# A change to a kernel

A Trainium2 kernel in raw Bass. Each change is traced through the code before it is run; then its result is given, and at the end why.

## The inputs

From the reference program:

~~~python
kernel_name = 'mk_gnn_preln_d4_gnn_r32_a97d9e'
~~~

The reference program's inputs, by name, type and shape:

~~~text
x: float32 [50000, 128]
src: int32 [50000]
dst: int32 [50000]
edge_attr_128: float32 [50000, 128]
edge_attr_32: float32 [50000, 32]
edge_type_8: int32 [50000]
L0_gnn_W1: float32 [256, 128]
L0_gnn_b1: float32 [128]
L0_gnn_W2: float32 [128, 128]
L0_gnn_b2: float32 [128]
L1_gnn_Wk: float32 [128, 128]
L1_gnn_bk: float32 [128]
L1_gnn_Wv: float32 [128, 128]
L1_gnn_bv: float32 [128]
L1_gnn_Wo: float32 [128, 128]
L1_gnn_bo: float32 [128]
L1_gnn_bn1_g: float32 [128]
L1_gnn_bn1_b: float32 [128]
L1_gnn_W1: float32 [256, 128]
L1_gnn_b1: float32 [256]
L1_gnn_W2: float32 [128, 256]
L1_gnn_b2: float32 [128]
L1_gnn_bn2_g: float32 [128]
L1_gnn_bn2_b: float32 [128]
L2_gnn_W_node: float32 [128, 128]
L2_gnn_W_center_node: float32 [128, 128]
L2_gnn_W_concat_node: float32 [256, 128]
L2_gnn_W_edge: float32 [32, 128]
L2_gnn_ln_weight: float32 [128]
L2_gnn_ln_bias: float32 [128]
L3_gnn_weight: float32 [8, 128, 128]
L3_gnn_bias: float32 [128]
~~~

## The kernel

This version passes the check below. Parts that the changes do not touch are left out, as marked.

~~~python
from contextlib import ExitStack
import numpy as np
import concourse.bass as bass
from concourse import mybir
ALU = mybir.AluOpType
ACT = mybir.ActivationFunctionType
F32 = mybir.dt.float32
BF16 = mybir.dt.bfloat16
I32 = mybir.dt.int32
P = 128
D = 128
TILES = 4
ROWS = TILES * P
# ... lines 14 to 16 left out
EDGE_DIM = 32
EPS = 1e-5
SLOPE = (1.0 / 8.0 + 1.0 / 3.0) / 2.0
# ... lines 20 to 25 stand in the diff
ENDING = 2
def steps_of(rows):
    s = rows // ROWS + 1
    return max(PEEL + UNROLL, -(-(s - ENDING) // UNROLL) * UNROLL) + ENDING
class Sizes:
    def __init__(self, nodes, edges):
        self.nodes = nodes
        self.steps = steps_of(max(nodes, edges))
        self.rows = self.steps * ROWS
def run_steps(eng, body, steps, lag):
    for i in range(PEEL):
        body(i, i % UNROLL)
    with eng.Fori(PEEL, steps - ENDING - UNROLL + 1, UNROLL) as i:
        for u in range(UNROLL):
            body(i + u, u)
    for i in range(steps - ENDING, steps + lag):
        body(i, i % UNROLL)
def live(j, steps):
    return not isinstance(j, int) or 0 <= j < steps
def begun(j):
    return not isinstance(j, int) or j >= 0
def moved(j, u, dmas=1):
    return (j - u % SLOTS) * (16 * dmas // SLOTS) + 16 * dmas
def all_moved(steps, u, dmas=1):
    return len(range(u, steps, SLOTS)) * 16 * dmas
def at(slots, u):
    return slots[u % len(slots)]
def rows_of(table, i):
    return table.rearrange("(s p t) d -> s p (t d)", p=P, t=TILES)[bass.ds(i, 1), :, :].rearrange(
        "s p c -> (s p) c")
# ... lines 56 to 66 left out
def flat(tile):
    return tile[:, :, :].rearrange("p t c -> p (t c)")
def spread(cols, n):
    return cols.unsqueeze(2).broadcast_to([cols.shape[0], cols.shape[1], n])
class Phase:
# ... lines 72 to 75 left out
    def slots(self, n, name, shape, dt=F32):
        return [self.sb(f"{name}{u}", shape, dt) for u in range(n)]
# ... lines 78 to 81 left out
    def sem(self, name):
        self.sems.append(self.nc.alloc_semaphore(f"{self.name}_{name}"))
        return self.sems[-1]
    def dma_sems(self, name, n=SLOTS):
        return [self.sem(f"{name}{u}") for u in range(n)]
    def loaded(self, name, shape, dt=F32):
        return self.slots(4, name, shape, dt), self.dma_sems(name + "_in")
    def made(self, name, shape, n=2, dt=F32):
        return self.slots(n, name, shape, dt), self.sem(name + "_ready")
# ... lines 91 to 97 left out
class Norm:
# ... lines 99 to 106 left out
    def moments_of(self, dve, x, i, u):
# ... lines 108 to 113 left out
        dve.sem_inc(self.turn, 1)
# ... lines 115 to 123 left out
    def scale_of(self, dve, i, u, used, weight=None):
# ... lines 125 to 135 left out
        dve.scalar_tensor_tensor(at(self.shift, u)[:, :], at(self.moments, u)[:, :, 0], -1.0, at(self.rstd, u)[:, :],
                                 ALU.mult, ALU.mult).then_inc(self.shift_done, 1)
# ... lines 138 to 147 left out
        self.ident = tile("ident", [D, D])
# ... lines 149 to 178 left out
        self.ln_w_rep = tile("ln_w_rep", [P, TILES, D])
        self.ln_b_rep = tile("ln_b_rep", [P, TILES, D])
        self.place = tile("place", [P, TILES])
        self.dump_row = tile("dump_row", [P, TILES])
        self.place_row = tile("place_row", [P, ROWS])
# ... lines 184 to 199 left out
def prepare(nc, size, a, scratch, out, k):
    S = size.steps
    with Phase(nc, "prep") as ph:
# ... lines 203 to 221 left out
        zero = ph.sb("zero", [P, TILES * MEAN_COLS])
# ... lines 223 to 245 left out
        block = ph.ctx.enter_context(nc.Block())
        @block.sync
        def _(sp):
# ... lines 249 to 265 left out
            for tile, src in ((k.b2_rep, a["L0_b2"]), (k.ln_w_rep, a["L2_ln_w"]), (k.ln_b_rep, a["L2_ln_b"])):
# ... lines 267 to 274 left out
        def _(act):
            act.wait_ge(lists_in, 5 * 16)
            act.wait_ge(weights_in, 16 * (21 + 4 * TILES))
# ... lines 278 to 284 stand in the diff
        @block.gpsimd
        def _(pool):
            pool.memset(zero[:, :], 0.0).then_inc(zero_ready, 1)
            pool.memset(k.ident[:, :], 0.0).then_inc(consts, 1)
            pool.wait_ge(consts, 1)
            pool.affine_select(out=k.ident[:, :], in_=k.ident[:, :], compare_op=ALU.not_equal, fill=1.0, base=0,
                               pattern=[[-1, P]], channel_multiplier=1).then_inc(consts, 1)
            pool.memset(k.ones32[:, :], 1.0).then_inc(consts, 1)
            pool.memset(k.ones_row[:, :], 1.0).then_inc(consts, 1)
            pool.memset(k.eps[:, :], EPS).then_inc(consts, 1)
            pool.iota(offset_i[:, :, :], [[-HEAD_DIM, HEADS], [0, HEAD_DIM]], base=0, channel_multiplier=1
                      ).then_inc(consts, 1)
            pool.iota(place_i[:, :], [[P, TILES]], base=1, channel_multiplier=1).then_inc(consts, 1)
            pool.iota(place_row_i[:, :], [[1, ROWS]], base=1, channel_multiplier=0).then_inc(consts, 1)
            pool.iota(edge_i[:, :], [[1, ROWS]], base=0, channel_multiplier=ROWS).then_inc(consts, 1)
        @block.tensor
        def _(pe):
            pe.wait_ge(consts, 9)
            for n in range(2):
                pe.wait_ge(rel_sums_ready, 2 * n + 1)
                pe.transpose(ps_a[0:32, 1, 0:S], totals[:, n, :], k.ident[0:S, 0:S]).then_inc(flipped, 1)
                if n == 1:
                    pe.transpose(ps_a[0:32, 2, 0:S], totals[:, 2, :], k.ident[0:S, 0:S]).then_inc(flipped, 1)
                pe.wait_ge(rel_sums_ready, 2 * n + 2)
                if n == 0:
                    pe.transpose(ps_b[0:S, 0, 0:32], carried[:, 0, 0:S], k.ident[0:32, 0:32]).then_inc(flipped, 1)
                else:
                    pe.transpose(ps_b[0:S, 1, 0:32], carried[:, 1, 0:S], k.ident[0:32, 0:32]).then_inc(flipped, 1)
                    pe.transpose(ps_b[0:S, 2, 0:32], carried[:, 2, 1:S + 1], k.ident[0:32, 0:32]).then_inc(flipped, 1)
# ... lines 314 to 323 left out
        def _(dve):
# ... lines 325 to 357 left out
            dve.sem_inc(rel_sums_ready, 1)
# ... lines 359 to 362 left out
            dve.sem_inc(rel_sums_ready, 1)
# ... lines 364 to 376 left out
            dve.sem_inc(rel_sums_ready, 1)
# ... lines 378 to 384 left out
            dve.sem_inc(rel_sums_ready, 1)
# ... lines 386 to 388 left out
            for r in range(RELS):
                done(dve.tensor_scalar(work[:, :], starts[:, r, :], carry[:, 1, r:r + 1], -FAR, ALU.max, ALU.add))
                done(dve.scalar_tensor_tensor(work2[:, :], ends[:, r, :], carry[:, 2, r:r + 1], work[:, :],
                                              ALU.min, ALU.subtract))
                done(dve.scalar_tensor_tensor(work2[:, :], raw[:, 3, :], float(r), work2[:, :], ALU.is_equal,
                                              ALU.mult))
                done(dve.tensor_tensor(inv_rel[:, :], inv_rel[:, :], work2[:, :], ALU.add))
            done(dve.reciprocal(inv_rel[:, :], inv_rel[:, :]))
            done(dve.tensor_scalar(inv_deg[:, :], inv_deg[:, :], carry[:, 1, RELS:RELS + 1], None, ALU.max))
            dve.tensor_scalar(first_at[:, :], inv_deg[:, :], 1.0, None, ALU.add)
            done(dve.scalar_tensor_tensor(inv_deg[:, :], edge_at[:, :], 1.0, inv_deg[:, :], ALU.add, ALU.subtract))
            done(dve.reciprocal(inv_deg[:, :], inv_deg[:, :]))
            dve.sem_inc(rel_sums_ready, 1)
# ... lines 402 to 409 left out
            dve.tensor_tensor(k.w2_plus_one[:, :], w2[:, :], k.ident[:, :], ALU.add)
            dve.sem_inc(tables_done, 1)
def gather(pool, tile, table, idx, col, sem):
    for t in range(TILES):
        pool.indirect_dma_start(out=tile[:, t, :], out_offset=None, in_=table,
                                in_offset=bass.IndirectOffsetOnAxis(ap=idx[:, col + t:col + t + 1], axis=0)
                                ).then_inc(sem, 16)
def scatter(pool, table, tile, idx, bound, sem):
    for t in range(TILES):
# ... lines 419 to 426 stand in the diff
    S = size.steps
    with Phase(nc, "e0") as ph:
        idx, idx_in = ph.loaded("idx", [P, 2 * TILES], I32)
        edge, edge_in = ph.loaded("edge", [D, ROWS])
        col, col_in = ph.loaded("col", [1, 2, ROWS], BF16)
        row, row_in = ph.loaded("row", [P, 4 * TILES], I32)
        x, x_in = ph.loaded("x", [P, TILES, D])
        h, h_ready = ph.made("h", [P, TILES, D])
        ht, ht_ready = ph.made("ht", [D, TILES, P])
        msg, msg_ready = ph.made("msg", [D, ROWS])
        run, run_ready = ph.made("run", [D, ROWS])
        res, res_ready = ph.made("res", [P, TILES, MEAN_COLS], 4)
        edge32, edge32_in = ph.loaded("edge32", [EDGE_DIM, ROWS])
        gate, gate_ready = ph.made("gate", [P, TILES, D], 4)
        gate_done, gate_out = ph.sem("gate_done"), ph.dma_sems("gate_out")
        zero, zero_ready = ph.sb("zero", [P, ROWS]), ph.sem("zero_ready")
        zeroed = ph.dma_sems("zeroed")
        scattered = ph.dma_sems("scattered")
        pool_turn = ph.sem("pool_turn")
# ... lines 446 to 449 left out
        block = ph.ctx.enter_context(nc.Block())
        @block.sync
        def _(sp):
            def body(i, u):
                if live(i, S):
                    if begun(i - 4):
                        sp.wait_ge(at(x_in, u), moved(i - 4, u, TILES))
                    sp.dma_start(at(idx, u)[:, :], idx_of(a, i)).then_inc(at(idx_in, u), 16)
# ... lines 458 to 471 left out
                if live(i, S):
                    sp.dma_start(rows_of(scratch["at_first"], i), zero[:, :]).then_inc(at(zeroed, u), 16)
            sp.wait_ge(zero_ready, 1)
            run_steps(sp, body, S, 1)
            for u in range(SLOTS):
                sp.wait_ge(zeroed[u], all_moved(S, u))
        @block.gpsimd
        def _(pool):
            def body(i, u):
                if live(i, S):
                    pool.wait_ge(at(idx_in, u), moved(i, u))
                    if begun(i - 4):
                        pool.wait_ge(h_ready, i - 3)
                    pool.sem_inc(pool_turn, 1)
                    gather(pool, at(x, u), a["x"], at(idx, u), 0, at(x_in, u))
                j = i - 4
                if live(j, S):
                    pool.wait_ge(res_ready, j + 1)
                    pool.sem_inc(pool_turn, 1)
                    scatter(pool, scratch["mean"], at(res, u), at(row, u), size.rows - 1, at(scattered, u))
            run_steps(pool, body, S, 4)
            for u in range(SLOTS):
                pool.wait_ge(scattered[u], all_moved(S, u, TILES))
        @block.vector
        def _(dve):
            dve.memset(zero[:, :], 0.0).then_inc(zero_ready, 1)
            def body(i, u):
# ... lines 499 to 514 left out
                if live(j, S):
# ... lines 516 to 522 left out
                    dve.tensor_tensor_scan(at(run, u - 1)[:, :], flat(at(ps_k, u - 1)), at(msg, u - 1)[:, :], before,
                                           ALU.mult, ALU.add).then_inc(run_ready, 1)
            run_steps(dve, body, S, 2)
        @block.scalar
        def _(act):
            def body(i, u):
                j = i - 1
                if live(j, S):
                    act.wait_ge(gate_ready, j + 1)
                    act.dma_start(rows_of(scratch["gate"], j), flat(at(gate, u - 1))).then_inc(at(gate_out, u - 1), 16)
# ... lines 533 to 551 left out
            for u in range(SLOTS):
                act.wait_ge(gate_out[u], all_moved(S, u))
# ... lines 554 to 594 left out
def mean_nodes(nc, size, a, scratch, k):
    S = size.steps
    with Phase(nc, "n0") as ph:
# ... lines 598 to 607 left out
        zero, zero_ready, zeroed = ph.sb("zero", [P, ROWS]), ph.sem("zero_ready"), ph.sem("zeroed")
        pool_turn = ph.sem("pool_turn")
        norm = Norm(ph, "norm")
        block = ph.ctx.enter_context(nc.Block())
        @block.sync
        def _(sp):
            def body(i, u):
                if live(i, S):
                    if begun(i - 4):
                        sp.wait_ge(biased_ready, i - 3)
                    sp.dma_start(flat(at(mean, u)), rows_of(scratch["mean"], i)).then_inc(at(mean_in, u), 16)
                    if begun(i - 4):
                        sp.wait_ge(x1_ready, i - 3)
                    sp.dma_start(flat(at(x, u)), rows_of(a["x"], i)).then_inc(at(x_in, u), 16)
            run_steps(sp, body, S, 0)
        @block.gpsimd
        def _(pool):
            def body(i, u):
                j = i - 1
                if live(j, S):
                    pool.wait_ge(first_edge_ready, j + 1)
                    pool.wait_ge(h1_ready, j + 1)
                    pool.sem_inc(pool_turn, 1)
                    scatter(pool, scratch["at_first"], at(h1, u - 1), at(first_edge, u - 1), size.rows - 1,
                            at(scattered, u - 1))
            run_steps(pool, body, S, 1)
            for u in range(SLOTS):
                pool.wait_ge(scattered[u], all_moved(S, u, TILES))
        @block.vector
        def _(dve):
            dve.memset(zero[:, :], 0.0).then_inc(zero_ready, 1)
            def body(i, u):
                if live(i, S):
# ... lines 641 to 651 left out
                    dve.scalar_tensor_tensor(at(first_edge, u)[:, :], place, -1.0, at(absent, u)[:, :], ALU.add,
                                             ALU.add).then_inc(first_edge_ready, 1)
# ... lines 654 to 657 left out
                if live(i, S):
# ... lines 659 to 661 left out
                    dve.scalar_tensor_tensor(at(leaky, u)[:, :, :], at(biased, u)[:, :, :], SLOPE,
                                             at(biased, u)[:, :, :], ALU.mult, ALU.max).then_inc(leaky_ready, 1)
# ... lines 664 to 675 left out
        def _(act):
            def body(i, u):
                j = i - 1
                if live(j, S):
# ... lines 680 to 685 left out
                    act.dma_start(rows_of(scratch["x1"], j), flat(at(x1, u - 1))).then_inc(at(x1_out, u - 1), 16)
                if live(i, S):
                    norm.std_of(act, k, i, u)
                if live(i - 2, S):
                    act.wait_ge(h1_ready, i - 1)
                    act.dma_start(rows_of(scratch["h1"], i - 2), flat(at(h1, u - 2))).then_inc(at(h1_out, u - 2), 16)
                    act.dma_start(rows_of(scratch["att"], i - 2), zero[:, :]).then_inc(zeroed, 16)
            act.wait_ge(zero_ready, 1)
            run_steps(act, body, S, 2)
            for u in range(SLOTS):
                act.wait_ge(x1_out[u], all_moved(S, u))
                act.wait_ge(h1_out[u], all_moved(S, u))
            act.wait_ge(zeroed, 16 * S)
def attention_edges(nc, size, a, scratch, k):
    S = size.steps
    with Phase(nc, "e1") as ph:
        idx, idx_in = ph.loaded("idx", [P, 2 * TILES], I32)
# ... lines 703 to 723 left out
        res, res_ready = ph.made("res", [P, TILES, D], 4)
        zero, zero_ready = ph.sb("zero", [P, ROWS]), ph.sem("zero_ready")
# ... lines 726 to 728 left out
        pool_turn, top_carried = ph.sem("pool_turn"), ph.sem("top_carried")
# ... lines 730 to 732 left out
        ps_hs, ps_hd, ps_k, ps_v, ps_r, ps_f, ps_s = (ph.ps(n) for n in ("hs", "hd", "k", "v", "r", "f", "s"))
        ps_d = ph.ps("d")
        block = ph.ctx.enter_context(nc.Block())
        @block.sync
        def _(sp):
            def body(i, u):
                if live(i, S):
# ... lines 740 to 743 left out
                    if begun(i - 4):
                        sp.wait_ge(at(hs_in, u), moved(i - 4, u, TILES))
                    sp.dma_start(at(idx, u)[:, :], idx_of(a, i)).then_inc(at(idx_in, u), 16)
# ... lines 747 to 753 stand in the diff
                    if begun(j - 4):
                        sp.wait_ge(at(scattered, u - 3), moved(j - 4, u - 3, TILES))
                    sp.dma_start(at(row, u - 3)[:, :], row_values_of(scratch, j)).then_inc(at(row_in, u - 3), 16)
            sp.wait_ge(zero_ready, 1)
            run_steps(sp, body, S, 3)
            for u in range(SLOTS):
                sp.wait_ge(zeroed[u], all_moved(S, u))
        @block.gpsimd
        def _(pool):
            def body(i, u):
                if live(i, S):
                    pool.wait_ge(at(idx_in, u), moved(i, u))
                    if begun(i - 4):
                        pool.wait_ge(hs_turned, i - 3)
                    pool.sem_inc(pool_turn, 1)
                    gather(pool, at(hs, u), scratch["h1"], at(idx, u), 0, at(hs_in, u))
                j = i - 5
                if live(j, S):
                    pool.wait_ge(at(row_in, u - 5), moved(j, u - 5))
                    pool.wait_ge(res_ready, j + 1)
                    pool.sem_inc(pool_turn, 1)
                    scatter(pool, scratch["att"], at(res, u - 5), at(row, u - 5), size.rows - 1, at(scattered, u - 5))
            run_steps(pool, body, S, 5)
            for u in range(SLOTS):
                pool.wait_ge(scattered[u], all_moved(S, u, TILES))
        @block.vector
        def _(dve):
            dve.memset(zero[:, :], 0.0).then_inc(zero_ready, 1)
            dve.memset(minus_low[:, :], -LOW).then_inc(minus_low_ready, 1)
            dve.memset(top[0][:, 0:1], 0.0).then_inc(top_carried, 1)
            def body(i, u):
# ... lines 785 to 794 left out
                if live(j, S):
# ... lines 796 to 806 left out
                    dve.tensor_tensor(at(pv, u)[:, :], at(v, u - 2)[:, :], e[:, 0, :], ALU.mult).then_inc(pv_ready, 1)
# ... lines 808 to 856 left out
                if live(i, S):
# ... lines 858 to 861 left out
                    dve.scalar_tensor_tensor(at(kq, u)[:, :], flat(ps_k), k.bk[:, :], at(hdt, u)[:, :], ALU.add,
                                             ALU.mult).then_inc(kq_ready, 1)
            run_steps(dve, body, S, 3)
        @block.scalar
        def _(act):
            act.wait_ge(minus_low_ready, 1)
            def body(i, u):
# ... lines 869 to 889 left out
                if live(j, S):
# ... lines 891 to 893 left out
                    act.activation(at(res, u - 4)[:, :, :], ps_r[:, :, :], ACT.Copy).then_inc(res_ready, 1)
# ... lines 895 to 973 left out
def attention_nodes(nc, size, scratch, k):
    S = size.steps
    with Phase(nc, "n1") as ph:
# ... lines 977 to 983 left out
        block = ph.ctx.enter_context(nc.Block())
        @block.sync
        def _(sp):
            def body(i, u):
                if live(i, S):
                    if begun(i - 4):
                        sp.wait_ge(total_ready, i - 3)
                    sp.dma_start(flat(at(h1, u)), rows_of(scratch["h1"], i)).then_inc(at(h1_in, u), 16)
                    sp.dma_start(flat(at(att, u)), rows_of(scratch["att"], i)).then_inc(at(att_in, u), 16)
            run_steps(sp, body, S, 0)
        @block.vector
        def _(dve):
            def body(i, u):
                if live(i, S):
                    dve.wait_ge(at(h1_in, u), moved(i, u))
                    dve.wait_ge(at(att_in, u), moved(i, u))
                    if begun(i - 2):
                        dve.wait_ge(turned, i - 1)
                    dve.tensor_tensor(at(total, u)[:, :, :], at(h1, u)[:, :, :], at(att, u)[:, :, :], ALU.add
                                      ).then_inc(total_ready, 1)
                j = i - 1
                if live(j, S):
                    cols = valid_columns(size, at(tt, u - 1), j)
                    if cols is not None:
                        dve.wait_ge(tt_ready, j + 1)
                        dve.bn_stats(k.bn_stats1[:, bass.ds(j, 1), :].rearrange("p a c -> p (a c)"), cols
                                     ).then_inc(stats_done, 1)
            run_steps(dve, body, S, 1)
        @block.tensor
        def _(pe):
            def body(i, u):
                if live(i, S):
                    pe.wait_ge(total_ready, i + 1)
                    if begun(i - 2):
                        pe.wait_ge(tt_ready, i - 1)
                    for t in range(TILES):
                        ins = pe.transpose(at(ps_t, u)[:, t, :], at(total, u)[:, t, :], k.ident[:, :])
                    ins.then_inc(turned, 1)
            run_steps(pe, body, S, 0)
        @block.scalar
        def _(act):
            def body(i, u):
                if live(i, S):
                    act.wait_ge(turned, i + 1)
                    if begun(i - 4):
                        act.wait_ge(at(tt_out, u), moved(i - 4, u))
                    if begun(i - 4):
                        act.wait_ge(stats_done, i - 3)
                    act.activation(at(tt, u)[:, :, :], at(ps_t, u)[:, :, :], ACT.Identity, bias=k.bo[:, :]
                                   ).then_inc(tt_ready, 1)
                j = i - 1
                if live(j, S):
                    act.wait_ge(tt_ready, j + 1)
                    act.dma_start(cols_of(scratch["tt"], j), flat(at(tt, u - 1))).then_inc(at(tt_out, u - 1), 16)
            run_steps(act, body, S, 1)
            for u in range(SLOTS):
                act.wait_ge(tt_out[u], all_moved(S, u))
class BatchNorm:
# ... lines 1042 to 1046 left out
    def vector(self, dve):
# ... lines 1048 to 1054 left out
        dve.tensor_tensor(self.shift[:, :], self.mv[:, 0:1], self.scale[:, :], ALU.mult).then_inc(self.step, 1)
# ... lines 1056 to 1062 left out
def feed_forward(nc, size, scratch, k):
    S = size.steps
    with Phase(nc, "ff") as ph:
# ... lines 1066 to 1074 left out
        block = ph.ctx.enter_context(nc.Block())
        @block.sync
        def _(sp):
            def body(i, u):
                if live(i, S):
                    if begun(i - 4):
                        sp.wait_ge(hb_ready, i - 3)
                    sp.dma_start(at(tt, u)[:, :], cols_of(scratch["tt"], i)).then_inc(at(tt_in, u), 16)
                j = i - 4
                if live(j, S):
                    sp.wait_ge(ut_ready, j + 1)
                    sp.dma_start(cols_of(scratch["ut"], j), flat(at(ut, u))).then_inc(at(ut_out, u), 16)
            run_steps(sp, body, S, 4)
            for u in range(SLOTS):
                sp.wait_ge(ut_out[u], all_moved(S, u))
# ... lines 1090 to 1132 left out
        def _(dve):
            bn.vector(dve)
            def body(i, u):
                j = i - 2
                if live(j, S):
                    dve.wait_ge(down_done, j + 1)
                    if begun(j - 4):
                        dve.wait_ge(at(ut_out, u - 2), moved(j - 4, u - 2))
                    if begun(j - 4):
                        dve.wait_ge(stats_done, j - 3)
                    dve.scalar_tensor_tensor(at(ut, u - 2)[:, :, :], at(ps_u, u)[:, :, :], k.ff_b2[:, :],
                                             at(hb, u - 2)[:, :, :], ALU.add, ALU.add).then_inc(ut_ready, 1)
                    cols = valid_columns(size, at(ut, u - 2), j)
                    if cols is not None:
                        dve.wait_ge(ut_ready, j + 1)
                        dve.bn_stats(k.bn_stats2[:, bass.ds(j, 1), :].rearrange("p a c -> p (a c)"), cols
                                     ).then_inc(stats_done, 1)
            run_steps(dve, body, S, 2)
def second_norm_nodes(nc, size, scratch, k):
    S = size.steps
    with Phase(nc, "n3") as ph:
# ... lines 1154 to 1156 left out
        x2, x2_ready = ph.made("x2", [P, TILES, D], 4)
# ... lines 1158 to 1160 left out
        pool_turn = ph.sem("pool_turn")
# ... lines 1162 to 1168 left out
        block = ph.ctx.enter_context(nc.Block())
        @block.sync
        def _(sp):
            def body(i, u):
                if live(i, S):
                    if begun(i - 4):
                        sp.wait_ge(vt_ready, i - 3)
                    sp.dma_start(at(ut, u)[:, :], cols_of(scratch["ut"], i)).then_inc(at(ut_in, u), 16)
                    if begun(i - 4):
                        sp.wait_ge(x2_ready, i - 3)
                    sp.dma_start(flat(at(x1, u)), rows_of(scratch["x1"], i)).then_inc(at(x1_in, u), 16)
                j = i - 5
                if live(j, S):
                    sp.wait_ge(own_ready, j + 1)
                    sp.dma_start(rows_of(scratch["sum"][0:size.rows, :], j), flat(at(own, u - 5))
                                 ).then_inc(at(own_out, u - 5), 16)
            run_steps(sp, body, S, 5)
            for u in range(SLOTS):
                sp.wait_ge(own_out[u], all_moved(S, u))
        @block.gpsimd
        def _(pool):
            def body(i, u):
                j = i - 3
                if live(j, S):
                    pool.wait_ge(first_edge_ready, j + 1)
                    pool.wait_ge(h2_ready, j + 1)
                    pool.sem_inc(pool_turn, 1)
                    scatter(pool, scratch["at_first"], at(h2, u - 3), at(first_edge, u - 3), size.rows - 1,
                            at(scattered, u - 3))
            run_steps(pool, body, S, 3)
            for u in range(SLOTS):
                pool.wait_ge(scattered[u], all_moved(S, u, TILES))
        @block.scalar
        def _(act):
            bn.scalar(act, k)
            def body(i, u):
# ... lines 1205 to 1217 left out
                if live(j, S):
                    act.wait_ge(x2_ready, j + 1)
                    act.dma_start(rows_of(scratch["x2"], j), flat(at(x2, u - 2))).then_inc(at(x2_out, u - 2), 16)
# ... lines 1221 to 1224 left out
                    norm.apply(act, at(h2, u - 2), at(x2, u - 2), ACT.Relu, j, u - 2).then_inc(h2_ready, 1)
# ... lines 1226 to 1229 left out
            for u in range(SLOTS):
                act.wait_ge(x2_out[u], all_moved(S, u))
# ... lines 1232 to 1260 left out
        def _(dve):
            bn.vector(dve)
            def body(i, u):
# ... lines 1264 to 1266 left out
                if live(j, S):
# ... lines 1268 to 1273 left out
                    dve.tensor_tensor(at(x2, u - 1)[:, :, :], at(ps_v, u - 1)[:, :, :], at(x1, u - 1)[:, :, :],
                                      ALU.add).then_inc(x2_ready, 1)
# ... lines 1276 to 1281 left out
                    norm.moments_of(dve, at(x2, u - 1), j, u - 1)
# ... lines 1283 to 1289 left out
def gated_edges(nc, size, a, scratch, k):
    S = size.steps
    with Phase(nc, "e2") as ph:
        idx, idx_in = ph.loaded("idx", [P, 2 * TILES], I32)
        gate, gate_in = ph.loaded("gate", [P, TILES, D])
        keys, keys_in = ph.loaded("keys", [P, ROWS], I32)
        col, col_in = ph.loaded("col", [1, 2, ROWS], BF16)
        hd, hd_in = ph.loaded("hd", [P, TILES, D])
        keep, keep_ready = ph.made("keep", [D, ROWS])
# ... lines 1299 to 1306 stand in the diff
        shift, shift_ready = ph.made("shift", [P, TILES])
# ... lines 1308 to 1314 stand in the diff
        keep_spread = ph.sem("keep_spread")
        ps_s, ps_r = ph.banks("s"), ph.banks("r")
        ps_t, ps_f, ps_p = (ph.ps(n) for n in ("t", "f", "p"))
        block = ph.ctx.enter_context(nc.Block())
        @block.sync
        def _(sp):
            def body(i, u):
                if live(i, S):
# ... lines 1323 to 1331 left out
                    sp.dma_start(at(idx, u)[:, :], idx_of(a, i)).then_inc(at(idx_in, u), 16)
                    if begun(i - 4):
                        sp.wait_ge(msg_ready, i - 3)
                    sp.dma_start(flat(at(gate, u)), rows_of(scratch["gate"], i)).then_inc(at(gate_in, u), 16)
                    if begun(i - 4):
                        sp.wait_ge(same_ready, i - 3)
                    sp.dma_start(at(keys, u)[:, :], a["src_lin"][bass.ds(i, 1), :].rearrange(
# ... lines 1339 to 1341 left out
        def _(pool):
            def body(i, u):
                j = i - 4
# ... lines 1345 to 1358 stand in the diff
                j = i - 1
                if live(j, S):
                    dve.wait_ge(proj_done, j + 1)
# ... lines 1362 to 1364 left out
                    dve.tensor_tensor(at(msg, u - 1)[:, :, :], ps_p[:, :, :], at(gate, u - 1)[:, :, :], ALU.mult
                                      ).then_inc(msg_ready, 1)
                    dve.wait_ge(same_ready, j + 1)
                    if begun(j - 1):
# ... lines 1369 to 1375 stand in the diff
                                      ).then_inc(gap_ready, 1)
                if live(i, S):
                    dve.wait_ge(at(idx_in, u), moved(i, u))
                    if begun(i - 2):
                        dve.wait_ge(shift_ready, i - 1)
                    dve.tensor_copy(at(mine, u)[:, :], at(idx, u)[:, 0:TILES]).then_inc(mine_ready, 1)
# ... lines 1382 to 1388 left out
                    dve.tensor_tensor_scan(flat(at(hdt, u)), at(keep, u)[:, :], flat(ps_t), before, ALU.mult, ALU.add
# ... lines 1390 to 1394 left out
                if live(i, S):
                    dve.wait_ge(at(keys_in, u), moved(i, u))
                    dve.wait_ge(mine_ready, i + 1)
                    if begun(i - 4):
                        dve.wait_ge(sums_done, i - 3)
# ... lines 1400 to 1406 stand in the diff
                    dve.wait_ge(gap_ready, j + 1)
                    dve.wait_ge(chosen_ready, j + 1)
                    dve.tensor_tensor(at(shift, u - 1)[:, :], at(gap, u - 1)[:, :], at(chosen, u - 1)[:, :], ALU.mult
# ... lines 1410 to 1416 stand in the diff
        @block.scalar
        def _(act):
            def body(i, u):
# ... lines 1420 to 1422 left out
                        act.wait_ge(hdt_ready, i - 1)
                    act.activation(at(keep, u)[:, :], flat(ps_f), ACT.Copy).then_inc(keep_ready, 1)
                j = i - 3
# ... lines 1426 to 1432 stand in the diff
                    act.wait_ge(sums_done, j + 1)
                    if begun(j - 2):
                        act.wait_ge(out_done, j - 1)
                    act.activation(at(sums, u)[:, :, :], at(ps_s, u)[:, :, :], ACT.Copy).then_inc(sums_ready, 1)
            run_steps(act, body, S, 3)
        @block.tensor
        def _(pe):
            def body(i, u):
# ... lines 1441 to 1448 left out
                if live(i, S):
# ... lines 1450 to 1452 left out
                    for t in range(TILES):
                        ins = pe.transpose(ps_t[:, t, :], at(hd, u)[:, t, :], k.ident[:, :])
# ... lines 1455 to 1470 left out
                if live(j, S):
                    pe.wait_ge(msg_ready, j + 1)
                    pe.wait_ge(same_ready, j + 1)
# ... lines 1474 to 1488 stand in the diff
        xb, xb_ready = ph.made("xb", [P, TILES, D], 4)
        x3, x3_ready = ph.made("x3", [P, TILES, D], 4)
# ... lines 1491 to 1497 stand in the diff
        @block.sync
        def _(sp):
            def body(i, u):
# ... lines 1501 to 1533 stand in the diff
                j = i - 3
                if live(j, S):
                    pe.wait_ge(x3_ready, j + 1)
                    if begun(j - 2):
                        pe.wait_ge(base_ready, j - 1)
                    pe.matmul(flat(at(ps_b, u - 3)), k.ident[:, :], flat(at(x3, u - 3)), start=True, stop=False)
                    pe.matmul(flat(at(ps_b, u - 3)), k.ones32[:, :], flat(k.rel_b_row), start=False, stop=True
                              ).then_inc(base_done, 1)
# ... lines 1542 to 1551 stand in the diff
        def _(dve):
            def body(i, u):
                if live(i - 1, S):
                    norm.scale_of(dve, i - 1, u - 1, zn_ready)
# ... lines 1556 to 1563 stand in the diff
                        dve.wait_ge(at(x3_out, u - 2), moved(j - 4, u - 2))
                    if begun(j - 4):
                        dve.wait_ge(base_done, j - 3)
                    dve.tensor_tensor(at(x3, u - 2)[:, :, :], at(zw, u)[:, :, :], at(xb, u - 2)[:, :, :], ALU.add
                                      ).then_inc(x3_ready, 1)
            run_steps(dve, body, S, 2)
        @block.scalar
        def _(act):
            def body(i, u):
                if live(i - 1, S):
                    if begun(i - 3):
                        act.wait_ge(zw_ready, i - 2)
                    norm.apply(act, at(zn, u - 1), at(ps_z, u - 1), ACT.Identity, i - 1, u - 1).then_inc(zn_ready, 1)
                j = i - 3
                if live(j, S):
                    act.wait_ge(x3_ready, j + 1)
                    act.dma_start(rows_of(scratch["x3"], j), flat(at(x3, u - 3))).then_inc(at(x3_out, u - 3), 16)
# ... lines 1581 to 1589 left out
                if live(j, S):
                    act.wait_ge(base_ready, j + 1)
                    act.dma_start(rows_of(out[0:size.rows, :], j), flat(at(base, u - 5))
                                  ).then_inc(at(base_out, u - 5), 16)
            run_steps(act, body, S, 5)
            for u in range(SLOTS):
                act.wait_ge(x3_out[u], all_moved(S, u))
                act.wait_ge(base_out[u], all_moved(S, u))
def relation_edges(nc, size, a, scratch, out, k):
    S = size.steps
    with Phase(nc, "e3") as ph:
        idx, idx_in = ph.loaded("idx", [P, 2 * TILES], I32)
# ... lines 1602 to 1608 left out
        msg, msg_ready = ph.made("msg", [D, ROWS])
        run, run_ready = ph.made("run", [D, ROWS])
        res, res_ready = ph.made("res", [P, TILES, D], 4)
        target, target_ready = ph.made("target", [P, TILES], 4, I32)
        added = ph.dma_sems("added")
        pool_turn = ph.sem("pool_turn")
# ... lines 1615 to 1619 left out
        block = ph.ctx.enter_context(nc.Block())
        @block.sync
        def _(sp):
            def body(i, u):
                if live(i, S):
                    if begun(i - 4):
                        sp.wait_ge(at(xs_in, u), moved(i - 4, u, TILES))
                    sp.dma_start(at(idx, u)[:, :], idx_of(a, i)).then_inc(at(idx_in, u), 16)
# ... lines 1628 to 1640 left out
        def _(pool):
            def body(i, u):
                if live(i, S):
                    pool.wait_ge(at(idx_in, u), moved(i, u))
                    if begun(i - 4):
                        pool.wait_ge(part_ready, i - 3)
                    pool.sem_inc(pool_turn, 1)
                    gather(pool, at(xs, u), scratch["x3"], at(idx, u), 0, at(xs_in, u))
                j = i - 5
                if live(j, S):
                    pool.wait_ge(target_ready, j + 1)
                    pool.wait_ge(res_ready, j + 1)
# ... lines 1653 to 1659 stand in the diff
        @block.vector
        def _(dve):
            def body(i, u):
# ... lines 1663 to 1666 left out
                if live(j, S):
# ... lines 1668 to 1674 left out
                    dve.tensor_tensor_scan(at(run, u - 3)[:, :], flat(at(ps_k, u - 3)), at(msg, u - 3)[:, :], before,
                                           ALU.mult, ALU.add).then_inc(run_ready, 1)
                    dve.wait_ge(at(again_in, u - 3), moved(j, u - 3))
                    if begun(j - 4):
                        dve.wait_ge(at(added, u - 3), moved(j - 4, u - 3, TILES))
                    dve.tensor_tensor(at(target, u - 3)[:, :], at(again, u - 3)[:, 0:TILES], k.dump_row[:, :],
# ... lines 1681 to 1696 left out
        def _(act):
            def body(i, u):
                j = i - 3
                if live(j, S):
# ... lines 1701 to 1703 left out
                    act.activation(at(msg, u - 3)[:, :], flat(at(ps_m, u - 3)), ACT.Copy).then_inc(msg_ready, 1)
# ... lines 1705 to 1707 left out
                if live(j, S):
                    act.wait_ge(out_done, j + 1)
                    if begun(j - 4):
                        act.wait_ge(at(added, u), moved(j - 4, u, TILES))
                    act.activation(at(res, u)[:, :, :], at(ps_r, u)[:, :, :], ACT.Copy).then_inc(res_ready, 1)
# ... lines 1713 to 1764 left out
def kernel(**inputs):
# ... lines 1766 to 1769 left out
    size = Sizes(nodes, edges)
    S, R = size.steps, size.rows
# ... lines 1772 to 1775 left out
    before = np.concatenate([np.full(1, -1, i32), dst[:-1]])
# ... lines 1777 to 1781 left out
    arrays = {
        "x": padded(g["x"], R, 0),
        "edge128T": padded(g["edge_attr_128"], R, 0).T,
        "edge32T": padded(g["edge_attr_32"], R, 0).T,
        "idx": np.concatenate([by_place(src), by_place(dst)], axis=2).reshape(P, S * 2 * TILES),
# ... lines 1787 to 1803 left out
    out = nc.dram_tensor("out", (R + ROWS, D), F32, kind="ExternalOutput").ap()
    def table(name, shape, dt=F32):
        return nc.dram_tensor(f"{name}_table", shape, dt).ap()
    scratch = {n: table(n, (R, D)) for n in ("gate", "x1", "h1", "at_first", "x2", "x3")}
# ... lines 1808 to 1814 stand in the diff
    scratch["row_tab"] = table("row_tab", (P, S, 4 * TILES), I32)
    build(nc, size, a, out, scratch)
    r = run_bass_kernel_spmd(nc, [arrays], core_ids=[0])
    return r.results[0]["out"][:nodes]
~~~

## The check

Each version is built for the chip and then run in the instruction-level simulator with its race detector on. The run must end, and the outputs must be finite and agree with the reference within bounds. A version can fail by a data race, a semaphore race, a deadlock, NaN or inf, wrong values, a read of memory that it has not written, or a refusal by the build. The simulator fills memory that was never written with NaN and refuses most reads of bytes that still belong to an earlier tile. The race detector takes semaphore waits and drains, with what follows from them, as order. Queue order serves between TensorE's matmuls and transposes, except in the row-tile case below; on another engine it does not order a compute instruction's write after an earlier compute instruction's read, whatever the distance. It also counts as data races, when nothing orders them, two engines on one PSUM bank and 32-partition quadrant, reads included; two matmuls from different row tiles of one tiling mode into one bank and quadrant; and two Pool instructions in which different Q7 cores both read or both write the same 16 partitions, the cores being counted from each operand's start partition. A wait on an engine's compute instruction covers its earlier compute instructions. Most reads of SBUF or PSUM bytes last written under another tensor's name are refused, padding included.

## Change 1, to the kernel above

~~~diff
--- before.py
+++ after.py
@@ -20,6 +20,7 @@
 FAR = float(1 << 22)
 LOW = 1e30
 MEAN_COLS = D + 1
+HALF = ROWS // 2
 PEEL = 8
 UNROLL = 4
 SLOTS = 4
@@ -278,7 +279,7 @@
             act.wait_ge(zero_ready, 1)
             act.dma_start(scratch["mean"].rearrange("(p r) d -> p (r d)", p=P).rearrange("p (s c) -> p s c", s=S),
                          zero[:, :].unsqueeze(1).broadcast_to([P, S, TILES * MEAN_COLS])).then_inc(zeroed, 16)
-            for table in (scratch["sum"], scratch["sum_odd"], out):
+            for table in (scratch["sum"], scratch["sum_high"], out):
                 act.dma_start(table[size.rows:size.rows + ROWS, :].rearrange("(p r) d -> p (r d)", p=P),
                              zero[:, 0:ROWS]).then_inc(zeroed, 16)
             act.wait_ge(zeroed, 4 * 16)
@@ -419,8 +420,8 @@
         pool.indirect_dma_start(out=table, out_offset=bass.IndirectOffsetOnAxis(ap=idx[:, t:t + 1], axis=0),
                                 in_=tile[:, t, :], in_offset=None, bounds_check=bound,
                                 oob_is_err=False).then_inc(sem, 16)
-def add_rows(pool, table, tile, idx, sem):
-    for t in range(TILES):
+def add_rows(pool, table, tile, idx, parts, sem):
+    for t in parts:
         pool.indirect_dma_start(out=table, out_offset=bass.IndirectOffsetOnAxis(ap=idx[:, t:t + 1], axis=0),
                                 in_=tile[:, t, :], in_offset=None, compute_op=ALU.add).then_inc(sem, 16)
 def mean_edges(nc, size, a, scratch, k):
@@ -747,7 +748,7 @@
                     if begun(i - 4):
                         sp.wait_ge(keep_spread, i - 3)
                     sp.dma_start(flat(at(col, u)), col_values_of(scratch, i)).then_inc(at(col_in, u), 16)
-                    sp.dma_start(rows_of(scratch["sum_odd"][0:size.rows, :], i), zero[:, :]
+                    sp.dma_start(rows_of(scratch["sum_high"][0:size.rows, :], i), zero[:, :]
                                  ).then_inc(at(zeroed, u), 16)
                 j = i - 3
                 if live(j, S):
@@ -1299,8 +1300,8 @@
         mine, mine_ready = ph.made("mine", [P, TILES])
         hdt, hdt_ready = ph.made("hdt", [D, TILES, P])
         msg, msg_ready = ph.made("msg", [P, TILES, D])
-        same, same_ready = ph.made("same", [P, TILES, ROWS], 4)
-        spare = ph.slots(TILES, "spare", [P, ROWS])
+        same, same_ready = ph.made("same", [P, TILES, HALF], 4)
+        spare = ph.slots(TILES, "spare", [P, HALF])
         last_place, last_ready = ph.made("last_place", [P, TILES])
         chosen, chosen_ready = ph.made("chosen", [P, TILES])
         gap, gap_ready = ph.made("gap", [P, TILES])
@@ -1308,7 +1309,7 @@
         target, target_ready = ph.made("target", [P, TILES], 4, I32)
         sums, sums_ready = ph.made("sums", [D, TILES, P])
         res, res_ready = ph.made("res", [P, TILES, D], 4)
-        added = ph.dma_sems("added")
+        added_low, added_high = ph.dma_sems("added_low"), ph.dma_sems("added_high")
         pool_turn, dve_turn = ph.sem("pool_turn"), ph.sem("dve_turn")
         turned, proj_done = ph.sem("turned"), ph.sem("proj_done")
         sums_done, out_done = ph.sem("sums_done"), ph.sem("out_done")
@@ -1345,14 +1346,18 @@
                 if live(j, S):
                     pool.wait_ge(target_ready, j + 1)
                     pool.wait_ge(res_ready, j + 1)
-                    if begun(j - 2):
-                        pool.wait_ge(at(added, u - 6), moved(j - 2, u - 6, TILES))
+                    if begun(j - 1):
+                        pool.wait_ge(at(added_low, u - 5), moved(j - 1, u - 5, 2))
                     pool.sem_inc(pool_turn, 1)
-                    table = scratch["sum"] if u % 2 == 0 else scratch["sum_odd"]
-                    add_rows(pool, table, at(res, u), at(target, u), at(added, u))
+                    add_rows(pool, scratch["sum"], at(res, u), at(target, u), (0, 1), at(added_low, u))
+                    if begun(j - 1):
+                        pool.wait_ge(at(added_high, u - 5), moved(j - 1, u - 5, 2))
+                    pool.sem_inc(pool_turn, 1)
+                    add_rows(pool, scratch["sum_high"], at(res, u), at(target, u), (2, 3), at(added_high, u))
             run_steps(pool, body, S, 4)
             for u in range(SLOTS):
-                pool.wait_ge(added[u], all_moved(S, u, TILES))
+                pool.wait_ge(added_low[u], all_moved(S, u, 2))
+                pool.wait_ge(added_high[u], all_moved(S, u, 2))
         @block.vector
         def _(dve):
             def body(i, u):
@@ -1369,7 +1374,8 @@
                         dve.wait_ge(last_ready, j)
                     dve.sem_inc(dve_turn, 1)
                     for t in range(TILES):
-                        ins = dve.tensor_tensor_reduce(spare[t][:, :], at(same, u - 1)[:, t, :], k.place_row[:, :],
+                        half = slice(t // 2 * HALF, (t // 2 + 1) * HALF)
+                        ins = dve.tensor_tensor_reduce(spare[t][:, :], at(same, u - 1)[:, t, :], k.place_row[:, half],
                                                        1.0, 0.0, ALU.mult, ALU.max, at(last_place, u - 1)[:, t:t + 1])
                     ins.then_inc(last_ready, 1)
                     dve.tensor_tensor(at(gap, u - 1)[:, :], at(mine, u - 1)[:, :], k.dump_row[:, :], ALU.subtract
@@ -1400,7 +1406,8 @@
                     if begun(i - 4):
                         dve.wait_ge(last_ready, i - 3)
                     for t in range(TILES):
-                        ins = dve.tensor_scalar(at(same, u)[:, t, :], at(keys, u)[:, :], at(mine, u)[:, t:t + 1],
+                        half = slice(t // 2 * HALF, (t // 2 + 1) * HALF)
+                        ins = dve.tensor_scalar(at(same, u)[:, t, :], at(keys, u)[:, half], at(mine, u)[:, t:t + 1],
                                                 None, ALU.is_equal)
                     ins.then_inc(same_ready, 1)
                 if live(j, S):
@@ -1410,7 +1417,8 @@
                                       ).then_inc(shift_ready, 1)
                     dve.wait_ge(shift_ready, j + 1)
                     if begun(j - 4):
-                        dve.wait_ge(at(added, u - 1), moved(j - 4, u - 1, TILES))
+                        dve.wait_ge(at(added_low, u - 1), moved(j - 4, u - 1, 2))
+                        dve.wait_ge(at(added_high, u - 1), moved(j - 4, u - 1, 2))
                     dve.tensor_tensor(at(target, u - 1)[:, :], at(shift, u - 1)[:, :], k.dump_row[:, :], ALU.add
                                       ).then_inc(target_ready, 1)
             run_steps(dve, body, S, 1)
@@ -1426,7 +1434,8 @@
                 if live(j, S):
                     act.wait_ge(out_done, j + 1)
                     if begun(j - 4):
-                        act.wait_ge(at(added, u - 3), moved(j - 4, u - 3, TILES))
+                        act.wait_ge(at(added_low, u - 3), moved(j - 4, u - 3, 2))
+                        act.wait_ge(at(added_high, u - 3), moved(j - 4, u - 3, 2))
                     act.activation(at(res, u - 3)[:, :, :], at(ps_r, u - 3)[:, :, :], ACT.Copy).then_inc(res_ready, 1)
                 j = i - 2
                 if live(j, S):
@@ -1474,15 +1483,16 @@
                     if begun(j - 2):
                         pe.wait_ge(sums_ready, j - 1)
                     for t in range(TILES):
-                        ins = pe.matmul(flat(at(ps_s, u)), at(msg, u)[:, t, :], at(same, u - 2)[:, t, :],
-                                        start=(t == 0), stop=(t == TILES - 1))
+                        half = slice(t // 2 * HALF, (t // 2 + 1) * HALF)
+                        ins = pe.matmul(flat(at(ps_s, u))[:, half], at(msg, u)[:, t, :], at(same, u - 2)[:, t, :],
+                                        start=(t % 2 == 0), stop=(t % 2 == 1))
                     ins.then_inc(sums_done, 1)
             run_steps(pe, body, S, 3)
 def gated_nodes(nc, size, scratch, out, k):
     S = size.steps
     with Phase(nc, "n4") as ph:
-        even, even_in = ph.loaded("even", [P, TILES, D])
-        odd, odd_in = ph.loaded("odd", [P, TILES, D])
+        low, low_in = ph.loaded("low", [P, TILES, D])
+        high, high_in = ph.loaded("high", [P, TILES, D])
         x2, x2_in = ph.loaded("x2", [P, TILES, D])
         zn, zn_ready = ph.made("zn", [P, TILES, D])
         zw, zw_ready = ph.made("zw", [P, TILES, D])
@@ -1491,7 +1501,6 @@
         base, base_ready = ph.made("base", [P, TILES, D], 4)
         x3_out, base_out = ph.dma_sems("x3_out"), ph.dma_sems("base_out")
         z_done, base_done = ph.sem("z_done"), ph.sem("base_done")
-        pool_turn = ph.sem("pool_turn")
         norm = Norm(ph, "norm")
         ps_z, ps_b = ph.banks("z"), ph.banks("b")
         block = ph.ctx.enter_context(nc.Block())
@@ -1501,33 +1510,14 @@
                 if live(i, S):
                     if begun(i - 4):
                         sp.wait_ge(z_done, i - 3)
-                    sp.dma_start(flat(at(even, u)), rows_of(scratch["sum"][0:size.rows, :], i)
-                                 ).then_inc(at(even_in, u), 16)
-                    sp.dma_start(flat(at(odd, u)), rows_of(scratch["sum_odd"][0:size.rows, :], i)
-                                 ).then_inc(at(odd_in, u), 16)
+                    sp.dma_start(flat(at(low, u)), rows_of(scratch["sum"][0:size.rows, :], i)
+                                 ).then_inc(at(low_in, u), 16)
+                    sp.dma_start(flat(at(high, u)), rows_of(scratch["sum_high"][0:size.rows, :], i)
+                                 ).then_inc(at(high_in, u), 16)
                     if begun(i - 4):
                         sp.wait_ge(xb_ready, i - 3)
                     sp.dma_start(flat(at(x2, u)), rows_of(scratch["x2"], i)).then_inc(at(x2_in, u), 16)
             run_steps(sp, body, S, 0)
-        @block.gpsimd
-        def _(pool):
-            def body(i, u):
-                if live(i, S):
-                    pool.wait_ge(at(x2_in, u), moved(i, u))
-                    if begun(i - 4):
-                        pool.wait_ge(x3_ready, i - 3)
-                    pool.sem_inc(pool_turn, 1)
-                    pool.tensor_tensor(at(xb, u)[:, :, :], at(x2, u)[:, :, :], k.ln_b_rep[:, :, :], ALU.add
-                                       ).then_inc(xb_ready, 1)
-                j = i - 1
-                if live(j, S):
-                    pool.wait_ge(zn_ready, j + 1)
-                    if begun(j - 2):
-                        pool.wait_ge(x3_ready, j - 1)
-                    pool.sem_inc(pool_turn, 1)
-                    pool.tensor_tensor(at(zw, u - 1)[:, :, :], at(zn, u - 1)[:, :, :], k.ln_w_rep[:, :, :], ALU.mult
-                                       ).then_inc(zw_ready, 1)
-            run_steps(pool, body, S, 1)
         @block.tensor
         def _(pe):
             def body(i, u):
@@ -1542,10 +1532,10 @@
                 if live(i, S):
                     if begun(i - 2):
                         pe.wait_ge(zn_ready, i - 1)
-                    pe.wait_ge(at(even_in, u), moved(i, u))
-                    pe.matmul(flat(at(ps_z, u)), k.ident[:, :], flat(at(even, u)), start=True, stop=False)
-                    pe.wait_ge(at(odd_in, u), moved(i, u))
-                    pe.matmul(flat(at(ps_z, u)), k.ident[:, :], flat(at(odd, u)), start=False, stop=True
+                    pe.wait_ge(at(low_in, u), moved(i, u))
+                    pe.matmul(flat(at(ps_z, u)), k.ident[:, :], flat(at(low, u)), start=True, stop=False)
+                    pe.wait_ge(at(high_in, u), moved(i, u))
+                    pe.matmul(flat(at(ps_z, u)), k.ident[:, :], flat(at(high, u)), start=False, stop=True
                               ).then_inc(z_done, 1)
             run_steps(pe, body, S, 3)
         @block.vector
@@ -1556,8 +1546,18 @@
                 if live(i, S):
                     dve.wait_ge(z_done, i + 1)
                     norm.moments_of(dve, at(ps_z, u), i, u)
+                    dve.wait_ge(at(x2_in, u), moved(i, u))
+                    if begun(i - 2):
+                        dve.wait_ge(x3_ready, i - 1)
+                    dve.tensor_tensor(at(xb, u)[:, :, :], at(x2, u)[:, :, :], k.ln_b_rep[:, :, :], ALU.add
+                                      ).then_inc(xb_ready, 1)
                 j = i - 2
                 if live(j, S):
+                    dve.wait_ge(zn_ready, j + 1)
+                    if begun(j - 2):
+                        dve.wait_ge(x3_ready, j - 1)
+                    dve.tensor_tensor(at(zw, u)[:, :, :], at(zn, u)[:, :, :], k.ln_w_rep[:, :, :], ALU.mult
+                                      ).then_inc(zw_ready, 1)
                     dve.wait_ge(zw_ready, j + 1)
                     dve.wait_ge(xb_ready, j + 1)
                     if begun(j - 4):
@@ -1653,7 +1653,7 @@
                     if begun(j - 1):
                         pool.wait_ge(at(added, u - 6), moved(j - 1, u - 6, TILES))
                     pool.sem_inc(pool_turn, 1)
-                    add_rows(pool, out, at(res, u - 5), at(target, u - 5), at(added, u - 5))
+                    add_rows(pool, out, at(res, u - 5), at(target, u - 5), range(TILES), at(added, u - 5))
             run_steps(pool, body, S, 5)
             for u in range(SLOTS):
                 pool.wait_ge(added[u], all_moved(S, u, TILES))
@@ -1808,7 +1808,7 @@
     scratch["mean"] = table("mean", (R, MEAN_COLS))
     scratch["att"] = table("att", (R, D))
     scratch["sum"] = table("sum", (R + ROWS, D))
-    scratch["sum_odd"] = table("sum_odd", (R + ROWS, D))
+    scratch["sum_high"] = table("sum_high", (R + ROWS, D))
     scratch["tt"] = table("tt", (D, R))
     scratch["ut"] = table("ut", (D, R))
     scratch["col_tab"] = table("col_tab", (S, 2, ROWS), BF16)
~~~

### Trace

Step 1. Hunks in the diff's order.
- Adds `HALF = ROWS // 2`, which is 256.
- prep: the third zeroed table is renamed `sum_high`.
- `add_rows` takes `parts`, the tiles to add.
- e1: the per-step zeroing goes to `sum_high`.
- e2 buffers: `same` (4 slots) and `spare` (4) shrink from 512 to 256 columns per tile; semaphores `added_low`, `added_high` (4 each) replace `added`.
- e2 Pool: tiles 0, 1 are added to `sum` and tiles 2, 3 to `sum_high`, each behind step j-1 of its own table.
- e2 DVE: `last_place` and `same` work over half the columns; `target` waits on both semaphores. ACT's `res` does likewise.
- e2 PE: two accumulation groups per `ps_s` bank, one per half.
- n4: `low`/`high` replace `even`/`odd`; `pool_turn` and the Pool block are gone; `xb` and `zw` move to DVE.
- e3: `add_rows` is given `range(TILES)`.
- kernel: the scratch table is renamed.

Step 2. Does the new table have contents before the first add? `scratch["sum_high"]` is declared with R + ROWS rows. prep writes rows `size.rows:size.rows + ROWS`. e1 writes rows `0:size.rows`, one `rows_of(..., i)` per step, and sp ends on `sp.wait_ge(zeroed[u], all_moved(S, u))`. In `sum`, rows 0 to R come from n3's `own`. Every row of both tables is written under its own name.

Step 3. Do the halves line up with the tiles? `pool.iota(place_i[:, :], [[P, TILES]], base=1, channel_multiplier=1)` gives place 128t + p + 1, and `place_row` is 1..512. Tiles 0 and 1 thus own places 1..256, columns 0..255, and `half` for t = 0, 1 is `slice(0, 256)`. For t = 2, 3 it is `slice(256, 512)`. Each operand is [128, 256]: `same[:, t, :]`, `keys[:, half]`, `place_row[:, half]`, `spare[t]`. The last equal edge in a half is chosen, so within one table the two adding DMAs of a step name each real row once; unchosen edges go to `dump_row`. One source row occurring in both halves lands in different tables, and n4 sums them.

Step 4. Does the second `start=True` spoil the first half in PSUM? `start=(t % 2 == 0), stop=(t % 2 == 1)`: t = 0 clears the bank's bits and writes columns 0..255; t = 1 adds to them. t = 2 clears the bits of the whole 2 KiB bank, though not its data, and writes 256..511; t = 3 adds there. The Trainium skill's page "PSUM — Partial Sum Buffer" says that a clear hurts only a group still open in the bank. The low group has had its last matmul by t = 2, so its values survive. Shapes: lhsT [128, 128], rhs [128, 256], out [128, 256]. All four run on TensorE in queue order, and `sums_done` is on the last.

Step 5. Are the adds to one table ordered? Pool has j = i - 4, whose slot is u; j - 1 has slot u - 5. `moved(j, u, 2)` is (j - u % 4) * 8 + 32.
- i = 4: j = 0, no wait; low 0 and high 0 go out, +32 each on slot 0.
- i = 5, u = 1: j - 1 = 0, slot (1 - 5) % 4 = 0, value 32. Exact.
- i = 9, u = 1: j = 5, j - 1 = 4, slot 0, value 4 * 8 + 32 = 64. Exact, two uses of 32.
The last steps are drained by `all_moved(S, u, 2)`. The accumulating DMAs to one table therefore never overlap between steps, and low j beside high j touches different tables.

Step 6. Can an increment of step j meet a wait meant for j - 4? DVE's `target` and ACT's `res` wait on both semaphores at j - 4. Pool issues step j only after `target_ready` and `res_ready` at j + 1, which follow those waits. So no later increment can fill the count, and the reuse of the `res` and `target` slots waits for both halves.

Step 7. n4 loads. `low_in` and `high_in` rise by 16 per step; PE waits `moved(i, u)` on each before its matmul and the slots are refilled after `z_done` i - 3. The pair sits in one group, `start=True, stop=False` then `start=False, stop=True`. That part holds.

Step 8. Which waits came over with the removed Pool block? The old Pool `xb` waited `x3_ready` at i - 3 for `begun(i - 4)`, which fits four `xb` slots. The new lines on DVE are:
`if begun(i - 2): dve.wait_ge(x3_ready, i - 1)`, followed by the write to `at(xb, u)`.
Can DVE itself have reached that count by then? The only printed increment is `dve.tensor_tensor(at(x3, u - 2)..., ALU.add).then_inc(x3_ready, 1)`, in the section `j = i - 2` of the same body, further down the same queue.

By hand:
- i = 0: `begun(-2)` is false; `xb` 0 is made. j = -2, not live.
- i = 1: `begun(-1)` is false; `xb` 1 is made. j = -1, not live. `x3_ready` is 0.
- i = 2: `begun(0)` is true, so DVE waits for `x3_ready` >= 1. That increment belongs to x3 of j = 0, which stands in body 2 after this wait.
DVE cannot pass its own wait. x3 of step i - 2 is always issued after `xb` of step i, so the count before it is i - 2 and never i - 1.

Step 9. Could another engine raise `x3_ready`? ACT and PE only wait on it: `act.wait_ge(x3_ready, j + 1)` for the store and `pe.wait_ge(x3_ready, j + 1)` for the base. The other printed user was Pool, and it only waited. The wait is an ordinary one in DVE's program, which the builder is not shown to reorder. Bodies 0..7 are peeled with integer i, so S does not matter.

Step 10. The remaining places. `zw` at j waits `x3_ready` at j - 1 for `begun(j - 2)`, that is, x3 of j - 2 = i - 4, made two bodies earlier; that is satisfiable. `zn_ready` at j + 1 = i - 1 comes from ACT's `norm.apply` for step i - 2, run in ACT's body i - 1, after DVE's `scale_of` in DVE's body i - 1; also satisfiable. ACT's `zw_ready` >= i - 2 in its body i asks for `zw` of i - 3, made in DVE body i - 1. sp's refill of `x2` still waits on `xb_ready`, which DVE now increments. The e3 call with `range(TILES)` is the old loop.

Step 11. Operands: `xb` reads `x2` and `ln_b_rep`, `zw` reads `zn` and `ln_w_rep`, all SBUF fp32 tiles of equal shape from partition 0, legal on VectorE. SBUF use falls in e2.

Step 12. Weighing. The e2 rework closes in steps 3 to 6 and the phases before n4 show no fault. In n4 every schedule brings DVE to the `x3_ready` >= 1 wait at i = 2, ahead of the only instruction that can satisfy it; PE, ACT and sp then stall behind it. The forecast is a deadlock in `gated_nodes`.

Verdict before the run: it deadlocks (chance of passing: 2 in 100).

### Result

The version deadlocked.

~~~text
DeadlockException: Deadlock detected!
simulate(): machine quiescent with 15 timeline(s) still parked — deadlock:
  Core 0: DVE waits for an instruction of its own.
  The program has branches, so an instruction said to be still to come may never run.
  Core 0: DVE is stuck at I-9980 (TensorTensor, kernel.py:1552): n4_x3_ready (Sem115) is 0 and must be >= 1. DVE I-9985 (TensorTensor, kernel.py:1567) would add 1, but comes 3 instructions after this wait, on the same engine; 13 more instructions would add to it.
  Core 0: ACT is stuck at I-10363 (EventSemaphore, just before kernel.py:142): n4_zw_ready (Sem113) is 0 and must be >= 1. DVE I-9982 (TensorTensor, kernel.py:1559) would add 1, but comes 1 instruction after I-9980, where DVE is stuck; 13 more instructions would add to it.
  Core 0: PE is stuck at I-9800 (Matmult, kernel.py:1529): n4_x3_ready (Sem115) is 0 and must be >= 1. DVE I-9985 (TensorTensor, kernel.py:1567) would add 1, but comes 3 instructions after I-9980, where DVE is stuck; 13 more instructions would add to it.
  Core 0: PL is stuck at I-10636 (EventSemaphore, just before kernel.py:97): barrier_Pool_Activation_PE_DVE_SP_gather (Sem96) is 
~~~

## Trying a fix

Step 8 found it: DVE I-9980 needs `n4_x3_ready` >= 1, but DVE I-9985 supplies it three instructions later. ACT and PE follow; the PL line is cut. `xb` has four slots, so the repair waits for x3 of i - 4, count i - 3. The `zw` wait is sound.

~~~diff
--- before.py
+++ after.py
@@ -1548,6 +1548,6 @@
                     norm.moments_of(dve, at(ps_z, u), i, u)
                     dve.wait_ge(at(x2_in, u), moved(i, u))
-                    if begun(i - 2):
-                        dve.wait_ge(x3_ready, i - 1)
+                    if begun(i - 4):
+                        dve.wait_ge(x3_ready, i - 3)
                     dve.tensor_tensor(at(xb, u)[:, :, :], at(x2, u)[:, :, :], k.ln_b_rep[:, :, :], ALU.add
                                       ).then_inc(xb_ready, 1)
~~~

At i = 4 DVE waits for count 1, which x3 of step 0 gave in body 2. The wait also orders the refill of an `xb` slot after its last reader. The two-slot `zw` wait names x3 of i - 4 too. No buffer or semaphore is added. The remaining risk is a fault in left-out `Norm` lines or in e3, which the deadlock may have hidden; it looks small. Chance of passing: 91 in 100.

The patched version passed the check.

The run confirms that asking for x3 of step i - 4 lets DVE through and that nothing hidden behind the deadlock fails the check; the patched version was not run on a chip. The patch cures the fault. DVE has already issued that x3 in body i - 2, and it is the last reader of the reused `xb` slot, so no needless order is added. `xb` and `zw` stay on DVE, and nothing of the change is given up.

## Why change 1 failed

An engine cannot pass a wait that only its own later instruction satisfies; the rule comes from the code and the message. Before the change the `xb` add sat on Pool, a queue apart from the one that makes x3, and its wait matched the four slots. A chip would hang too (not run): the Trainium skill's page "Debugging Trainium Hangs" lists unsatisfiable semaphore waits as a cause.

The trace in hindsight. Step 8 decided it and holds, and step 9 ruled out another incrementer among the printed lines. Recounted: in step 5 the value for j - 1 = 4 is 4 * 8 + 32 = 64, two uses of 32; in step 10 the `zw` wait at j - 1 asks for x3 of i - 4, made in body i - 2. Step 3's claim about `dump_row` and unchosen edges leans partly on left-out lines for `chosen`. The patched version's pass agrees with steps 2, 4, 5 and 6 on the `sum_high` contents, the two groups in `ps_s` and the paired add semaphores, for the check and not for a chip.

To carry over. When an instruction moves onto the engine that increments the semaphore it waits for, recount the wait against that engine's own program order in the first body where it is live, and against the buffer's real slot count.
